# A change to a kernel

A Trainium2 kernel in raw Bass. Each change is traced through the code before it is run; then its result is given, and at the end why.

## The inputs

From the reference program:

~~~python
kernel_name = 'mk_prb_d1_jaxref_r8_52fa06'
_drawn_inputs = setup_inputs
def setup_inputs(seed: int=0):
    np.random.seed(seed)
    _w = jnp.asarray
    def _L0_attn_setup():
        import jax, jax.numpy as jnp
        import numpy as np
        BATCH, SEQ, EMBED = (8, 128, 256)
        HEADS, LATENT = (16, 64)
        HEAD_DIM = EMBED // HEADS
        NOPE = HEAD_DIM // 4
        ROPE_D = HEAD_DIM - NOPE
        THETA = 10000.0
        def _rope_tables(seq_len):
            freqs = 1.0 / THETA ** (jnp.arange(0, ROPE_D, 2, dtype=jnp.float32) / ROPE_D)
            emb = jnp.arange(seq_len, dtype=jnp.float32)[:, None] * freqs[None, :]
            return (jnp.cos(emb), jnp.sin(emb))
        def _apply_rope(x, cos, sin):
            xe, xo = (x[..., ::2], x[..., 1::2])
            return jnp.concatenate([xe * cos - xo * sin, xo * cos + xe * sin], axis=-1)
        key = jax.random.key(seed)
        ks = jax.random.split(key, 5)
        x = jax.random.normal(ks[0], (BATCH, SEQ, EMBED), jnp.float32)
        Wq = jax.random.normal(ks[1], (EMBED, EMBED), jnp.float32) * 0.02
        Wkv_down = jax.random.normal(ks[2], (EMBED, LATENT), jnp.float32) * 0.02
        Wk_up = jax.random.normal(ks[3], (LATENT, EMBED), jnp.float32) * 0.02
        Wv_up = jax.random.normal(ks[4], (LATENT, EMBED), jnp.float32) * 0.02
        return {'x': x, 'Wq': Wq, 'Wkv_down': Wkv_down, 'Wk_up': Wk_up, 'Wv_up': Wv_up}
    _L0_attn_in = _L0_attn_setup()
    def _L0_ffn_setup():
        import jax, jax.numpy as jnp
        import numpy as np
        BLOCK = 128
        MAXVAL = 448.0
        def _quant_dequant(x_flat):
            xb = x_flat.reshape(-1, BLOCK)
            s = jnp.max(jnp.abs(xb), axis=1, keepdims=True) / MAXVAL
            q = (xb / s).astype(jnp.float8_e4m3fn)
            return (q.astype(jnp.float32) * s).reshape(x_flat.shape)
        key = jax.random.key(seed)
        k1, k2 = jax.random.split(key)
        B, T, D, OUT = (4, 512, 256, 256)
        x = jax.random.normal(k1, (B, T, D), dtype=jnp.float32)
        limit = float(np.sqrt(6.0 / (D + OUT)))
        weight = jax.random.uniform(k2, (OUT, D), minval=-limit, maxval=limit, dtype=jnp.float32)
        return {'x': x, 'weight': weight}
    _L0_ffn_in = _L0_ffn_setup()
    _d = {'L0_attn_x': _L0_attn_in['x'], 'L0_attn_Wq': _L0_attn_in['Wq'], 'L0_attn_Wkv_down': _L0_attn_in['Wkv_down'], 'L0_attn_Wk_up': _L0_attn_in['Wk_up'], 'L0_attn_Wv_up': _L0_attn_in['Wv_up'], 'L0_ffn_weight': _L0_ffn_in['weight']}
    _x0 = _d['L0_attn_x']
    _d['L0_attn_x'] = jax.random.normal(jax.random.fold_in(jax.random.key(seed), 1), (2, 1024, 256), dtype=_x0.dtype)
    del _x0
    return _d
def setup_inputs(seed=0):
    import zlib
    import numpy as np
    out = dict(_drawn_inputs(seed))
    spreads = {}
    factors = {'L0_attn_Wq': 8.0, 'L0_attn_Wkv_down': 8.0, 'L0_attn_Wk_up': 8.0, 'L0_attn_Wv_up': 8.0}
    for name, (base, spread) in spreads.items():
        noise = np.random.default_rng([zlib.crc32(name.encode()), seed]).standard_normal(out[name].shape)
        drawn = base * np.exp(spread * noise) if base else spread * noise
        out[name] = jnp.asarray(drawn.astype(out[name].dtype))
    for name, factor in factors.items():
        out[name] = (out[name] * factor).astype(out[name].dtype)
    return out
~~~

## The kernel

This version passes the check below. Parts that the changes do not touch are left out, as marked.

~~~python
from contextlib import ExitStack
import concourse.bass as bass
from concourse import mybir
ALU = mybir.AluOpType
ACT = mybir.ActivationFunctionType
AX = mybir.AxisListType
F32 = mybir.dt.float32
BF16 = mybir.dt.bfloat16
U32 = mybir.dt.uint32
P = 128
BATCH, SEQ, EMBED = 2, 1024, 256
HEADS, LATENT = 16, 64
HEAD_DIM = EMBED // HEADS
# ... lines 14 to 18 left out
TILES = BATCH * SEQ // P
SEQ_TILES = SEQ // P
CHUNK = 512
CT = CHUNK // P
CHUNKS = BATCH * SEQ // CHUNK
CPB = SEQ // CHUNK
HG = 4
GROUPS = BATCH * HEADS // HG
GPB = HEADS // HG
HALF = HEAD_DIM // 2
EH = EMBED // P
PARTS = 3
Q_SLOTS = [0, 0, 0, 1, 1, 2]
K_SLOTS = [0, 1, 2, 0, 1, 0]
SPLIT_ROWS = len(Q_SLOTS) * HEAD_DIM
ALL_ROWS = SPLIT_ROWS + 2
VC = 32
QBLOCK = 128
FP8_MAX = 448.0
FP8_LEAST_NORMAL = 2.0 ** -6
ROUND_3_BITS = 1.5 * 2.0 ** 20
# ... lines 40 to 43 left out
BANKS_S = list(range(NS))
BANKS_T = list(range(NS, NS + NT))
BANKS_O = [NS + NT, NS + NT + 1]
# ... lines 47 to 52 stand in the diff
    units += [[(h, i, j, 1) for h in range(HG)] for i, j in ((0, 0), (4, 4), (2, 2), (6, 6))]
    return units
QUADS = [
# ... lines 56 to 65 left out
UNITS = max_units()
NQ = len(QUADS)
HALF_FIRST = [0, 2]
HALF_LAST = [3, 8]
def diagonals(q):
    out, col = [], 0
    for _, j, q0, n in QUADS[q]:
        if q0 == j:
            out.append(col)
        col += n * P
# ... lines 76 to 130 stand in the diff
    at = {e: n for n, e in enumerate(order)}
    assert len(at) == len(order)
    filling, fillings, turn = {}, [0] * 8, {"s": 0, "t": 0, "a": 0}
    def take(key, kind, banks):
        b = banks[turn[kind] % len(banks)]
        turn[kind] += 1
        filling[key] = (b, fillings[b])
        fillings[b] += 1
    for e in order:
        if e[0] == "s":
            take(e, "s", BANKS_S)
        elif e[0] == "t":
            take(e, "t", BANKS_T)
        elif e[0] == "pv":
            for half in range(2):
                if e[2] == HALF_LAST[half]:
# ... lines 147 to 164 stand in the diff
    with ExitStack() as ctx:
        def sb(name, shape, dt=F32):
            return ctx.enter_context(nc.sbuf_tensor(name, shape, dt))
        def sem(name):
            return ctx.enter_context(nc.semaphore(name))
        xs = sb("xs", [P, TILES, EMBED])
        wq_sb = sb("wq_sb", [P, EH, EMBED])
        wkd_sb = sb("wkd_sb", [P, EH, LATENT])
        wku_sb = sb("wku_sb", [LATENT, EMBED])
        wv_sb = sb("wv_sb", [LATENT, EMBED])
        w_sb = sb("w_sb", [P, EH, EMBED])
        cos_sb = sb("cos_sb", [P, SEQ])
        sin_sb = sb("sin_sb", [P, SEQ])
        ident = sb("ident", [P, P])
        ident_bf = sb("ident_bf", [P, P], BF16)
        mask_bf = sb("mask_bf", [P, 4, P], BF16)
        stats = sb("stats", [P, CT, 6])
        moments = sb("moments", [P, TILES, 2])
        variance = sb("variance", [P, TILES])
        deviation = sb("deviation", [P, TILES])
        rstd = sb("rstd", [P, TILES])
        newton = sb("newton", [P, TILES])
# ... lines 187 to 195 stand in the diff
        kt = sb("kt", [ALL_ROWS, KQ_SLOTS, HG, SEQ], BF16)
        block_max = sb("block_max", [P, 2, HG, SEQ_TILES, SEQ_TILES])
        neg_max = sb("neg_max", [P, HG * SEQ_TILES])
        shift_parts = sb("shift_parts", [P, 2 * HG * SEQ_TILES], BF16)
        shift_t = sb("shift_t", [2 * HG * SEQ_TILES, P], BF16)
        probs = sb("probs", [P, PR, HG, CHUNK])
        o_sb = sb("o_sb", [P, 2, CHUNK])
        inv_sum = sb("inv_sum", [P, 2, CT, HG])
        attn = sb("attn", [P, 2, CT, HG, HEAD_DIM])
# ... lines 205 to 214 stand in the diff
        bank_drained = [sem(f"bank_drained{b}") for b in range(8)]
        x_loaded = [sem(f"x_loaded{c}") for c in range(CHUNKS)]
        w_loaded = sem("w_loaded")
        wffn_loaded = sem("wffn_loaded")
        tables_loaded = sem("tables_loaded")
        consts_set = sem("consts_set")
        psum_cleared = sem("psum_cleared")
        dve_chain = sem("dve_chain")
        pool_chain = sem("pool_chain")
        var_ready = sem("var_ready")
        dev_ready = sem("dev_ready")
        xn_ready = sem("xn_ready")
        rotated_ready = sem("rotated_ready")
        part1_ready = sem("part1_ready")
        rest_ready = sem("rest_ready")
        part2_ready = sem("part2_ready")
        part3_ready = sem("part3_ready")
        parts_stored = [sem(f"parts_stored{k}") for k in range(2)]
        kq_loaded = [sem(f"kq_loaded{k}") for k in range(KQ_SLOTS)]
        shift_split = sem("shift_split")
        shift_placed = sem("shift_placed")
        probs_zeroed = sem("probs_zeroed")
        pv_done = sem("pv_done")
        attn_added = sem("attn_added")
# ... lines 239 to 244 stand in the diff
            return ps[:, filling[key][0], :]
        def wait_filled(eng, key):
            b, n = filling[key]
            eng.wait_ge(bank_filled[b], n + 1)
        def wait_free(eng, key):
            b, n = filling[key]
            if n:
                eng.wait_ge(bank_drained[b], n)
        def wait_drained(eng, key):
            b, n = filling[key]
            eng.wait_ge(bank_drained[b], n + 1)
        def filled(ins, key):
# ... lines 257 to 315 stand in the diff
                    sp.dma_start(out[b].rearrange("(t p) e -> p t e", p=P),
                                 xs[:, b * SEQ_TILES:(b + 1) * SEQ_TILES, :]).then_inc(out_stored, 16)
                    outs += 16
            sp.wait_ge(out_stored, outs)
        @block.gpsimd
        def _(pool):
            chain = [0]
            def link(ins):
                chain[0] += 1
                ins.then_inc(pool_chain, 1)
                pool.wait_ge(pool_chain, chain[0])
# ... lines 327 to 330 left out
            link(nc.gpsimd.memset(kt[SPLIT_ROWS:ALL_ROWS, :, :, :].rearrange("p a b n -> p (a b n)").bitcast(F32),
                                  TWO_BF16_ONES))
            for m in (ident, ident_bf):
                nc.gpsimd.affine_select(out=m[:, :], in_=m[:, :], compare_op=ALU.not_equal, fill=1.0,
                                        base=0, pattern=[[-1, P]], channel_multiplier=1)
# ... lines 336 to 354 stand in the diff
                    wait_drained(pool, ("t", g, q, HG - 1))
                    for n, col in enumerate(DIAGONALS[q]):
                        v = probs[:, quads[g, q] % PR, :, col:col + P]
                        ins = nc.gpsimd.affine_select(out=v, in_=v, compare_op=ALU.is_ge, fill=0.0, base=0,
                                                      pattern=[[0, HG], [1, P]], channel_multiplier=-1)
                    ins.then_inc(probs_zeroed, 1)
                elif e[0] == "ot":
                    _, g, half = e
                    b, h0 = g // GPB, (g % GPB) * HG
                    t0 = b * SEQ_TILES + half * CT
                    wait_drained(pool, e)
                    for pair in range(2):
                        key = ("ffn", t0 // CT, pair)
                        if at[key] < at[e]:
                            wait_drained(pool, key)
                    dst = xs[:, t0:t0 + CT, h0 * HEAD_DIM:(h0 + HG) * HEAD_DIM]
                    src = attn[:, half, :, :, :].rearrange("p t h d -> p t (h d)")
# ... lines 372 to 402 stand in the diff
                                         ACT.Sqrt).then_inc(dev_ready, 1)
                elif e[0] == "xt":
                    _, c, eh = e
                    wait_filled(act, e)
                    if c >= 2:
                        wait_filled(act, ("proj", 0, c - 2, 1))
                    drained(nc.scalar.activation(xnt[:, c % 2, eh, :], bank(e), ACT.Copy), e)
                elif e[0] == "v":
                    _, c, pair = e
# ... lines 412 to 415 left out
                    drained(nc.scalar.activation(v_sb[:, c // CPB, t0:t0 + 2, :, 0:HEAD_DIM],
                                                 bank(e).rearrange("p (t h d) -> p t h d", t=2, h=HEADS),
                                                 ACT.Copy), e)
                elif e[0] == "part1":
                    n = split_count[e[1:]]
# ... lines 421 to 438 stand in the diff
                    wait_filled(act, e)
                    if h == 0 and n >= PR:
                        act.wait_ge(pv_done, n - PR + 1)
                    drained(nc.scalar.activation(probs[:, n % PR, h, :], bank(e), ACT.Exp, scale=SCALE), e)
                elif e[0] == "oev":
                    _, g, half = e
                    key = ("o", g, half)
                    act.wait_ge(pv_done, pv_count[g, HALF_LAST[half]])
                    drained(nc.scalar.activation(o_sb[:, half, :], bank(key), ACT.Copy), key)
# ... lines 448 to 461 stand in the diff
            def link(ins):
                chain[0] += 1
                ins.then_inc(dve_chain, 1)
                dve.wait_ge(dve_chain, chain[0])
            nc.vector.memset(block_max[:, :, :, :, :], LOWEST)
            for b in BANKS_O:
# ... lines 468 to 474 stand in the diff
                    for t in range(CT):
                        ins = nc.vector.bn_stats(stats[:, t, :], xs[:, c * CT + t, :])
                    link(ins)
                    for t in range(CT):
                        ins = nc.vector.bn_aggr(moments[:, c * CT + t, :], stats[:, t, :])
# ... lines 480 to 485 stand in the diff
                    link(nc.vector.tensor_tensor(newton[:, cs], newton[:, cs], variance[:, cs], ALU.mult))
                    link(nc.vector.tensor_scalar(newton[:, cs], newton[:, cs], -0.5, 1.5, ALU.mult, ALU.add))
                    link(nc.vector.tensor_tensor(rstd[:, cs], rstd[:, cs], newton[:, cs], ALU.mult))
                    for t in range(c * CT, (c + 1) * CT):
# ... lines 490 to 492 left out
                elif e[0] == "ckv":
                    wait_filled(dve, e)
                    if e[1] >= 2:
                        wait_filled(dve, ("proj", 1, e[1] - 2, 1))
# ... lines 497 to 523 stand in the diff
                    unit = UNITS[u]
                    h, i, j, n = unit[0]
                    wait_filled(dve, e)
                    to = block_max[:, g % 2, h:h + len(unit), i, j:j + n]
                    drained(nc.vector.tensor_reduce(
                        to, bank(e).rearrange("p (h j n) -> p h j n", h=len(unit), n=P), axis=AX.X, op=ALU.max), e)
                elif e[0] == "max":
# ... lines 531 to 536 left out
                    if g:
                        key = ("shift", g - 1)
                        dve.wait_ge(bank_filled[filling[key][0]], filling[key][1] + 1)
                    link(nc.vector.tensor_copy(shift_parts[:, 0:m], neg_max[:, :]))
                    nc.vector.tensor_tensor(shift_parts[:, m:2 * m], neg_max[:, :], shift_parts[:, 0:m],
                                            ALU.subtract).then_inc(shift_split, 1)
                elif e[0] == "ot":
                    _, g, half = e
                    wait_filled(dve, e)
                    if g:
                        dve.wait_ge(attn_added, ot_count[g - 1, half])
                    o = bank(e).rearrange("p (t h d) -> p t h d", t=CT, h=HG)
                    link(nc.vector.reciprocal(inv_sum[:, half, :, :], o[:, :, :, HEAD_DIM]))
                    ins = nc.vector.tensor_tensor(
                        attn[:, half, :, :, :], o[:, :, :, 0:HEAD_DIM],
                        inv_sum[:, half, :, :].unsqueeze(3).to_broadcast([P, CT, HG, HEAD_DIM]), ALU.mult)
# ... lines 553 to 559 stand in the diff
                        dve.wait_ge(dequantized, quant_count[c] - 1)
                    link(nc.vector.tensor_reduce(amax[:, 0:n], src, axis=AX.X, op=ALU.max,
# ... lines 562 to 573 stand in the diff
                    wait_filled(dve, e)
                    v = xs[:, t0:t0 + 2, :]
                    earlier = [k for k in ot_count if (k[0] // GPB, k[1]) == (c // CPB, c % CPB)
                               and at[("ot",) + k] < at[e]]
                    if earlier:
                        dve.wait_ge(attn_added, max(ot_count[k] for k in earlier))
                    ins = nc.vector.tensor_tensor(v, bank(e).rearrange("p (t n) -> p t n", t=2), v, ALU.add)
                    drained(ins, e)
        @block.tensor
        def _(pe):
            pe.wait_ge(consts_set, 1)
            pe.wait_ge(psum_cleared, 1)
            for e in order:
                if e[0] == "xt":
                    _, c, eh = e
                    pe.wait_ge(xn_ready, chunk_count[c])
# ... lines 590 to 594 left out
                elif e[0] == "ckv":
                    c = e[1]
                    for eh in range(EH):
                        wait_drained(pe, ("xt", c, eh))
                    if c == 0:
                        pe.wait_ge(w_loaded, 64)
                    wait_free(pe, e)
                    for eh in range(EH):
                        ins = nc.tensor.matmul(bank(e)[0:LATENT, :], wkd_sb[:, eh, :], xnt[:, c % 2, eh, :],
# ... lines 604 to 622 stand in the diff
                    wait_free(pe, e)
                    for t in range(2):
                        tok = (2 * pair + t) * P
                        ins = nc.tensor.matmul(bank(e)[:, t * EMBED:(t + 1) * EMBED], ckvt[:, c % 2, tok:tok + P],
                                               wv_sb[:, :], start=True, stop=True)
                    filled(ins, e)
                elif e[0] == "s":
                    _, g, u = e
                    if u == 0:
                        pe.wait_ge(kq_loaded[g % KQ_SLOTS], 16 * 12 * (g // KQ_SLOTS + 1))
                    wait_free(pe, e)
                    unit, k = UNITS[u], g % KQ_SLOTS
# ... lines 635 to 658 left out
                elif e[0] == "t":
                    _, g, q, h = e
                    if q == 0 and h == 0:
                        pe.wait_ge(shift_placed, 32 * (g + 1))
# ... lines 663 to 669 left out
                elif e[0] == "pv":
                    _, g, q = e
                    b = g // GPB
                    n = quads[g, q]
                    wait_drained(pe, ("t", g, q, HG - 1))
# ... lines 675 to 680 left out
                    for s, (half, j, q0, w) in enumerate(QUADS[q]):
                        c0 = (q0 - half * CT) * P
# ... lines 683 to 689 left out
                        if s == len(QUADS[q]) - 1:
                            ins.then_inc(pv_done, 1)
                elif e[0] == "ot":
                    _, g, half = e
                    wait_drained(pe, ("o", g, half))
                    wait_free(pe, e)
                    for t in range(CT):
                        ins = nc.tensor.transpose(bank(e)[:, t * P:(t + 1) * P], o_sb[:, half, t * P:(t + 1) * P],
                                                  ident[:, :])
                    filled(ins, e)
                elif e[0] == "xdt":
                    _, c, k = e
# ... lines 702 to 708 stand in the diff
                    wait_free(pe, e)
# ... lines 710 to 716 stand in the diff
                    for k in range(EH):
                        wait_drained(pe, ("xdt", c, k))
                    wait_drained(pe, ("wt",))
                    wait_free(pe, e)
# ... lines 721 to 727 stand in the diff
    import numpy as np
    freqs = np.float32(1.0) / np.power(np.float32(THETA), np.arange(0, ROPE, 2, dtype=np.float32) / np.float32(ROPE))
    angle = freqs.astype(np.float32)[:, None] * np.arange(SEQ, dtype=np.float32)[None, :]
    still = np.zeros((NOPE // 2, SEQ), np.float32)
# ... lines 732 to 737 left out
def kernel(**inputs):
# ... lines 739 to 741 left out
    cos, sin = rope_tables()
# ... lines 743 to 760 left out
~~~

## The check

Each version is built for the chip and then run in the instruction-level simulator with its race detector on. The run must end, and the outputs must be finite and agree with the reference within bounds. A version can fail by a data race, a semaphore race, a deadlock, NaN or inf, wrong values, a read of memory that it has not written, or a refusal by the build. The simulator fills memory that was never written with NaN and refuses most reads of bytes that still belong to an earlier tile. The race detector takes semaphore waits and drains, with what follows from them, as order. Queue order serves between TensorE's matmuls and transposes, except in the row-tile case below; on another engine it does not order a compute instruction's write after an earlier compute instruction's read, whatever the distance. It also counts as data races, when nothing orders them, two engines on one PSUM bank and 32-partition quadrant, reads included; two matmuls from different row tiles of one tiling mode into one bank and quadrant; and two Pool instructions in which different Q7 cores both read or both write the same 16 partitions, the cores being counted from each operand's start partition. A wait on an engine's compute instruction covers its earlier compute instructions. Most reads of SBUF or PSUM bytes last written under another tensor's name are refused, padding included.

## Change 1, to the kernel above

~~~diff
--- before.py
+++ after.py
@@ -47,6 +47,8 @@
 BANKS_A = list(range(NS + NT + 2, NS + NT + 2 + NA))
 KQ_SLOTS = 3
 PR = 3
+LOADS = 6
+LEAD = 2
 def max_units():
     units = [[(h, i, j, 4)] for i, j in ((3, 0), (7, 0), (7, 4), (4, 0), (5, 0), (6, 0)) for h in range(HG)]
     units += [[(h, i, j, 2) for h in (hp, hp + 1)] for i, j in ((1, 0), (2, 0), (5, 4), (6, 4)) for hp in (0, 2)]
@@ -76,55 +78,67 @@
     return out
 DIAGONALS = [diagonals(q) for q in range(NQ)]
 def plan():
-    def front(c):
-        return [[("ln", c), ("xt", c, 0), ("xt", c, 1)], [("ckv", c)],
-                [("proj", 0, c), ("rope", 0, c), ("part1", 0, c)],
-                [("proj", 1, c), ("rest1", 0, c), ("part2", 0, c), ("part3", 0, c), ("rope", 1, c), ("part1", 1, c)],
-                [("v", c, 0), ("rest1", 1, c), ("part2", 1, c), ("part3", 1, c)], [("v", c, 1)]]
-    def ffn(c):
-        return [[("scale", c)], [("quant", c)], [("round", c)], [("xdt", c, 0)], [("xdt", c, 1)],
-                [("ffn", c, 0)], [("ffn", c, 1)]]
-    order = [("ln", 0), ("ln", 1)]
-    for c in range(CPB):
-        for piece in front(c):
-            order += [e for e in piece if e[0] != "ln"]
-    order += [("load", 0), ("load", 1), ("load", 2)]
-    order += [("s", 0, u) for u in range(len(UNITS))] + [("max", 0), ("shift", 0)]
-    side = []
-    for c in range(CPB, CHUNKS):
-        side += front(c)
-    side += [[("scale", "w")], [("quant", "w")], [("round", "w")], [("wt",)]]
-    for c in range(CHUNKS):
-        side += ffn(c)
-    for g in range(GROUPS):
-        left = list(range(len(UNITS))) if g + 1 < GROUPS else []
-        for q in range(NQ):
-            for h in range(HG):
-                if left:
-                    order.append(("s", g + 1, left.pop(0)))
-                order.append(("t", g, q, h))
-            if left and q % 2 == 0:
-                order.append(("s", g + 1, left.pop(0)))
-            if DIAGONALS[q]:
-                order.append(("diag", g, q))
-            if q >= 2:
-                order.append(("pv", g, q - 2))
-            if q - 2 == HALF_LAST[0]:
-                order.append(("oev", g, 0))
-            if q == NQ - 2:
-                order.append(("ot", g, 0))
-                if g + 1 < GROUPS:
-                    order.append(("max", g + 1))
-            if side:
-                order += side.pop(0)
-        if g + 1 < GROUPS:
+    order = [("stats", 0), ("root", 0), ("norm", 0), ("stats", 1), ("root", 1), ("xt", 0, 0), ("xt", 0, 1),
+             ("norm", 1), ("ckv", 0), ("xt", 1, 0), ("xt", 1, 1), ("proj", 0, 0, 0), ("proj", 0, 0, 1),
+             ("rope", 0, 0), ("proj", 1, 0, 0), ("proj", 1, 0, 1), ("part1", 0, 0), ("rope", 1, 0), ("ckv", 1),
+             ("rest", 0, 0), ("part1", 1, 0), ("part2", 0, 0), ("proj", 0, 1, 0), ("rest", 1, 0), ("proj", 0, 1, 1),
+             ("part3", 0, 0), ("part2", 1, 0), ("rope", 0, 1), ("proj", 1, 1, 0), ("part1", 0, 1), ("proj", 1, 1, 1),
+             ("part3", 1, 0), ("rope", 1, 1), ("rest", 0, 1), ("part1", 1, 1), ("part2", 0, 1), ("v", 0, 0),
+             ("rest", 1, 1), ("part3", 0, 1), ("part2", 1, 1), ("part3", 1, 1)]
+    order += [("load", 0, n) for n in range(LOADS)]
+    order += [(k, c) for c in range(CPB, CHUNKS) for k in ("stats", "root", "norm")]
+    order += [("v", 0, 1), ("v", 1, 0), ("v", 1, 1)]
+    order += [("load", g, n) for g in (1, 2) for n in range(LOADS)]
+    jobs = []
+    for n, c in enumerate(range(CPB, CHUNKS)):
+        jobs.append((8 * n, [
+            [("xt", c, 0)], [("xt", c, 1)], [("ckv", c)], [("proj", 0, c, 0)], [("proj", 0, c, 1)],
+            [("rope", 0, c), ("proj", 1, c, 0)], [("part1", 0, c), ("proj", 1, c, 1)],
+            [("rest", 0, c), ("rope", 1, c)], [("part2", 0, c), ("v", c, 0)], [("part3", 0, c), ("part1", 1, c)],
+            [("v", c, 1), ("rest", 1, c)], [("part2", 1, c)], [("part3", 1, c)]]))
+    for n, c in enumerate(["w"] + list(range(CHUNKS))):
+        jobs.append((20 + 6 * n, [[("scale", c)], [("quant", c)], [("expo", c)], [("round", c)], [("dequant", c)], []] + (
+            [[("wt",)]] if c == "w" else [[("xdt", c, 0), ("xdt", c, 1)], [("ffn", c, 0)], [("ffn", c, 1)]])))
+    side = [[e for start, pieces in jobs if start <= n < start + len(pieces) for e in pieces[n - start]]
+            for n in range(max(start + len(pieces) for start, pieces in jobs))]
+    maxima = [(g, u) for g in range(GROUPS) for u in range(len(UNITS))]
+    for n in range(len(UNITS) + LEAD * HG):
+        order.append(("s",) + maxima.pop(0))
+        if n % 5 == 4:
+            order += side.pop(0)
+        if n == len(UNITS) - 1:
+            order.append(("max", 0))
+        if n == len(UNITS) + 1:
+            order.append(("shift", 0))
+    steps = [(g, q) for g in range(GROUPS) for q in range(NQ)]
+    for n, (g, q) in enumerate(steps):
+        for h in range(HG):
+            if maxima:
+                order.append(("s",) + maxima.pop(0))
+            order.append(("t", g, q, h))
+            if h == 1 and n >= 2:
+                order.append(("pv",) + steps[n - 2])
+                if steps[n - 2][1] in HALF_LAST:
+                    order.append(("oev", steps[n - 2][0], HALF_LAST.index(steps[n - 2][1])))
+        if DIAGONALS[q]:
+            order.append(("diag", g, q))
+        if q < LOADS and KQ_SLOTS <= g - 1 + KQ_SLOTS < GROUPS and g - 1 + KQ_SLOTS != GPB:
+            order.append(("load", g - 1 + KQ_SLOTS, q))
+        if q == NQ - LEAD - 1 and g + 1 < GROUPS:
+            order.append(("max", g + 1))
+        if q == NQ - LEAD and g + 1 < GROUPS:
             order.append(("shift", g + 1))
-        order += [("pv", g, NQ - 2), ("pv", g, NQ - 1), ("oev", g, 1), ("ot", g, 1)]
-        if g + KQ_SLOTS < GROUPS:
-            order.append(("load", g + KQ_SLOTS))
-        if (g + 1) % GPB == 0:
-            order.append(("out", g // GPB))
-    assert not side
+        if n >= 3 and steps[n - 3][1] in HALF_LAST:
+            order.append(("ot", steps[n - 3][0], HALF_LAST.index(steps[n - 3][1])))
+            if steps[n - 3] == (GPB - 1, NQ - 1):
+                order.append(("out", 0))
+        elif side:
+            order += side[0]
+            if ("part3", 1, CHUNKS - 1) in side.pop(0):
+                order += [("load", GPB, n) for n in range(LOADS)]
+    assert not side and not maxima
+    g = GROUPS - 1
+    order += [("pv", g, NQ - 2), ("pv", g, NQ - 1), ("oev", g, 1), ("ot", g, 1), ("out", 1)]
     return order
 def build(nc, x, wq, wkd, wku, wv, wffn, cos, sin, out):
     order = plan()
@@ -147,18 +161,15 @@
                     b = BANKS_O[half]
                     filling["o", e[1], half] = (b, fillings[b])
                     fillings[b] += 1
-        elif e[0] == "proj":
-            take(e + (0,), "a", BANKS_A)
-            take(e + (1,), "a", BANKS_A)
-        elif e[0] in ("xt", "ckv", "v", "shift", "ot", "xdt", "ffn", "wt"):
+        elif e[0] in ("proj", "xt", "ckv", "v", "shift", "ot", "xdt", "ffn", "wt"):
             take(e, "a", BANKS_A)
     ring = {e: n for n, e in enumerate(e for e in order if e[0] == "t")}
     quads = {e[1:3]: n // HG for e, n in ring.items()}
     diag_count = {e[1:]: n + 1 for n, e in enumerate(e for e in order if e[0] == "diag")}
     pv_count = {e[1:]: n + 1 for n, e in enumerate(e for e in order if e[0] == "pv")}
     ot_count = {e[1:]: n + 1 for n, e in enumerate(e for e in order if e[0] == "ot")}
-    split_count = {e[1:]: n + 1 for n, e in enumerate(e for e in order if e[0] == "proj")}
-    chunk_count = {e[1]: n + 1 for n, e in enumerate(e for e in order if e[0] == "ln")}
+    split_count = {e[1:3]: n + 1 for n, e in enumerate(e for e in order if e[0] == "proj" and e[3] == 0)}
+    chunk_count = {e[1]: n + 1 for n, e in enumerate(e for e in order if e[0] == "stats")}
     quant_count = {e[1]: n + 1 for n, e in enumerate(e for e in order if e[0] == "scale")}
     ffn_count = {e[1:]: n + 1 for n, e in enumerate(e for e in order if e[0] == "ffn")}
     xdt_count = {e[1:]: n + 1 for n, e in enumerate(e for e in order if e[0] == "xdt")}
@@ -187,9 +198,9 @@
         xn = sb("xn", [P, TILES, EMBED])
         xnt = sb("xnt", [P, 2, EH, CHUNK])
         ckvt = sb("ckvt", [LATENT, 2, CHUNK])
-        rope_products = sb("rope_products", [P, 4, CHUNK])
-        rotated = sb("rotated", [P, 2, CHUNK])
-        rest = sb("rest", [P, 2, CHUNK])
+        rope_products = sb("rope_products", [P, 2, 4, CHUNK])
+        rotated = sb("rotated", [P, 2, 2, CHUNK])
+        rest = sb("rest", [P, 2, 2, CHUNK])
         parts = sb("parts", [P, 2, PARTS, 2, CHUNK], BF16)
         v_sb = sb("v_sb", [P, BATCH, SEQ_TILES, HEADS, 17])
         qt = sb("qt", [ALL_ROWS, KQ_SLOTS, HG, SEQ], BF16)
@@ -205,10 +216,8 @@
         amax = sb("amax", [P, 8])
         qscale = sb("qscale", [P, 8])
         qinv = sb("qinv", [P, 8])
-        qx = sb("qx", [P, 8, QBLOCK])
         qexp = sb("qexp", [P, 8, QBLOCK])
-        xdt = sb("xdt", [P, EH, CHUNK])
-        wt = sb("wt", [P, EH, EMBED])
+        wt = wq_sb
         ps = ctx.enter_context(nc.psum_tensor("ps", [P, 8, 512], F32))
         scratch = nc.dram_tensor("split_scratch", [2, BATCH, PARTS, 2, P, SEQ], BF16).ap()
         bank_filled = [sem(f"bank_filled{b}") for b in range(8)]
@@ -239,6 +248,7 @@
         scales_ready = sem("scales_ready")
         scaled_ready = sem("scaled_ready")
         exponents_ready = sem("exponents_ready")
+        rounded = sem("rounded")
         dequantized = sem("dequantized")
         out_stored = sem("out_stored")
         def bank(key):
@@ -257,59 +267,61 @@
             ins.then_inc(bank_filled[filling[key][0]], 1)
         def drained(ins, key):
             ins.then_inc(bank_drained[filling[key][0]], 1)
-        def quant_source(c):
+        def quant_blocks(c):
             if c == "w":
                 return w_sb[:, :, :].rearrange("p a (k f) -> p (a k) f", f=QBLOCK), EH * EMBED // QBLOCK
             return (xn[:, c * CT:(c + 1) * CT, :].rearrange("p a (k f) -> p (a k) f", f=QBLOCK),
                     CT * EMBED // QBLOCK)
+        def rotate(eng, unit, e):
+            n = split_count[e[1:]]
+            products, to = rope_products[:, n % 2, :, :], rotated[:, n % 2, :, :]
+            wait_drained(eng, ("proj",) + e[1:] + (1,))
+            if n > 2:
+                eng.wait_ge(rest_ready, n - 2)
+            unit.tensor_tensor(to[:, 0, :], products[:, 0, :], products[:, 3, :], ALU.subtract)
+            unit.tensor_tensor(to[:, 1, :], products[:, 2, :], products[:, 1, :], ALU.add).then_inc(rotated_ready, 1)
         block = ctx.enter_context(nc.Block())
         @block.sync
         def _(sp):
             xv = x.rearrange("b (t p) e -> p (b t) e", p=P)
-            sp.dma_start(xs[:, 0:CT, :], xv[:, 0:CT, :]).then_inc(x_loaded[0], 16)
+            def load_x(c):
+                sp.dma_start(xs[:, c * CT:(c + 1) * CT, :], xv[:, c * CT:(c + 1) * CT, :]).then_inc(x_loaded[c], 16)
+            load_x(0)
             sp.dma_start(wkd_sb[:, :, :], wkd.rearrange("(a p) n -> p a n", p=P)).then_inc(w_loaded, 16)
+            load_x(1)
             sp.dma_start(wq_sb[:, :, :], wq.rearrange("(a p) n -> p a n", p=P)).then_inc(w_loaded, 16)
             sp.dma_start(wku_sb[:, :], wku).then_inc(w_loaded, 16)
             sp.dma_start(wv_sb[:, :], wv).then_inc(w_loaded, 16)
-            for row in range(HALF):
-                for dst, src in ((cos_sb, cos), (sin_sb, sin)):
-                    sp.dma_start(dst[row * HEADS:(row + 1) * HEADS, :],
-                                 src[row:row + 1, :].partition_broadcast(HEADS)).then_inc(tables_loaded, 16)
-            for c in range(1, CHUNKS):
-                sp.dma_start(xs[:, c * CT:(c + 1) * CT, :], xv[:, c * CT:(c + 1) * CT, :]).then_inc(x_loaded[c], 16)
+            for dst, src in ((cos_sb, cos), (sin_sb, sin)):
+                rows = bass.AP(src.tensor, src.offset, [[SEQ, HALF], [0, HEADS], [1, SEQ]])
+                sp.dma_start(dst[:, :], rows).then_inc(tables_loaded, 16)
+            for c in range(2, CHUNKS):
+                load_x(c)
             sp.dma_start(w_sb[:, :, :], wffn.rearrange("(a p) n -> p a n", p=P)).then_inc(wffn_loaded, 16)
             outs = 0
             for e in order:
-                if e[0] == "part3":
+                if e[0] in ("part1", "part2", "part3"):
                     _, t, c = e
-                    n = split_count[t, c]
+                    n, part = split_count[t, c], int(e[0][-1]) - 1
                     b, c0 = c // CPB, (c % CPB) * CHUNK
-                    sp.wait_ge(part3_ready, n)
-                    for part in range(PARTS):
-                        sp.dma_start(scratch[t, b, part, :, :, c0:c0 + CHUNK].rearrange("a p n -> p a n"),
-                                     parts[:, n % 2, part, :, :]).then_inc(parts_stored[n % 2], 16)
+                    sp.wait_ge((part1_ready, part2_ready, part3_ready)[part], n)
+                    sp.dma_start(scratch[t, b, part, :, :, c0:c0 + CHUNK].rearrange("a p n -> p a n"),
+                                 parts[:, n % 2, part, :, :]).then_inc(parts_stored[n % 2], 16)
                 elif e[0] == "load":
-                    g = e[1]
+                    _, g, portion = e
                     b, h0 = g // GPB, (g % GPB) * HG
-                    for k in range(2):
-                        sp.wait_ge(parts_stored[k], 16 * PARTS * CPB * (b + 1))
-                    if g >= KQ_SLOTS:
-                        sp.wait_ge(pv_done, pv_count[g - KQ_SLOTS, NQ - 1])
+                    if portion == 0:
+                        for k in range(2):
+                            sp.wait_ge(parts_stored[k], 16 * PARTS * CPB * (b + 1))
+                        if g >= KQ_SLOTS:
+                            wait_filled(sp, ("t", g - KQ_SLOTS, NQ - 1, HG - 1))
                     for t, (dst, slots) in enumerate(((qt, Q_SLOTS), (kt, K_SLOTS))):
                         rows = scratch[t, b].rearrange("s a (d h) n -> (s a d) (h n)", h=HEADS)
-                        for s, part in enumerate(slots):
-                            sp.dma_start(dst[s * HEAD_DIM:(s + 1) * HEAD_DIM, g % KQ_SLOTS, :, :]
-                                         .rearrange("p h n -> p (h n)"),
-                                         rows[part * HEAD_DIM:(part + 1) * HEAD_DIM, h0 * SEQ:(h0 + HG) * SEQ])\
-                              .then_inc(kq_loaded[g % KQ_SLOTS], 16)
-                elif e[0] == "shift":
-                    g = e[1]
-                    wait_drained(sp, e)
-                    n = HG * SEQ_TILES
-                    for part in range(2):
-                        row = SPLIT_ROWS + part
-                        sp.dma_start(qt[row:row + 1, g % KQ_SLOTS, :, :].rearrange("p h (i n) -> p (h i) n", n=P),
-                                     shift_t[part * n:(part + 1) * n, :]).then_inc(shift_placed, 16)
+                        part = slots[portion]
+                        sp.dma_start(dst[portion * HEAD_DIM:(portion + 1) * HEAD_DIM, g % KQ_SLOTS, :, :]
+                                     .rearrange("p h n -> p (h n)"),
+                                     rows[part * HEAD_DIM:(part + 1) * HEAD_DIM, h0 * SEQ:(h0 + HG) * SEQ])\
+                          .then_inc(kq_loaded[g % KQ_SLOTS], 16)
                 elif e[0] == "out":
                     b = e[1]
                     sp.wait_ge(attn_added, ot_count[(b + 1) * GPB - 1, 1])
@@ -336,19 +348,12 @@
             nc.gpsimd.affine_select(out=mask_bf[:, :, :], in_=mask_bf[:, :, :], compare_op=ALU.is_ge, fill=MASKED,
                                     base=0, pattern=[[0, 4], [-1, P]], channel_multiplier=1).then_inc(consts_set, 1)
             for e in order:
-                if e[0] == "rope":
-                    n = split_count[e[1:]]
-                    wait_drained(pool, ("proj",) + e[1:] + (1,))
-                    if n > 1:
-                        pool.wait_ge(rest_ready, n - 1)
-                    nc.gpsimd.tensor_tensor(rotated[:, 0, :], rope_products[:, 0, :], rope_products[:, 3, :],
-                                            ALU.subtract)
-                    nc.gpsimd.tensor_tensor(rotated[:, 1, :], rope_products[:, 2, :], rope_products[:, 1, :],
-                                            ALU.add).then_inc(rotated_ready, 1)
+                if e[0] == "rope" and e[2] >= CPB:
+                    rotate(pool, nc.gpsimd, e)
                 elif e[0] == "part3":
                     n = split_count[e[1:]]
                     pool.wait_ge(part2_ready, n)
-                    nc.gpsimd.tensor_tensor(parts[:, n % 2, 2, :, :], rest[:, :, :], parts[:, n % 2, 1, :, :],
+                    nc.gpsimd.tensor_tensor(parts[:, n % 2, 2, :, :], rest[:, n % 2, :, :], parts[:, n % 2, 1, :, :],
                                             ALU.subtract).then_inc(part3_ready, 1)
                 elif e[0] == "diag":
                     _, g, q = e
@@ -372,31 +377,27 @@
                     nc.gpsimd.tensor_tensor(dst, dst, src, ALU.add).then_inc(attn_added, 1)
                 elif e[0] == "quant":
                     c = e[1]
-                    src, n = quant_source(c)
+                    v, n = quant_blocks(c)
                     pool.wait_ge(scales_ready, quant_count[c])
-                    for key in at:
-                        if key[0] in ("xdt", "wt") and at[key] < at[e]:
-                            before = key
-                    if quant_count[c] > 1:
-                        wait_filled(pool, before)
-                    nc.gpsimd.tensor_tensor(qx[:, 0:n, :], src,
+                    nc.gpsimd.tensor_tensor(v, v,
                                             qinv[:, 0:n].unsqueeze(2).to_broadcast([P, n, QBLOCK]),
                                             ALU.mult).then_inc(scaled_ready, 1)
                 elif e[0] == "round":
                     c = e[1]
-                    _, n = quant_source(c)
+                    v, n = quant_blocks(c)
                     pool.wait_ge(exponents_ready, quant_count[c])
-                    link(nc.gpsimd.tensor_scalar(qexp[:, 0:n, :], qexp[:, 0:n, :], FP8_LEAST_NORMAL, ROUND_3_BITS,
-                                                 ALU.max, ALU.mult))
-                    link(nc.gpsimd.tensor_tensor(qx[:, 0:n, :], qx[:, 0:n, :], qexp[:, 0:n, :], ALU.add))
-                    link(nc.gpsimd.tensor_tensor(qx[:, 0:n, :], qx[:, 0:n, :], qexp[:, 0:n, :], ALU.subtract))
-                    nc.gpsimd.tensor_tensor(qx[:, 0:n, :], qx[:, 0:n, :],
-                                            qscale[:, 0:n].unsqueeze(2).to_broadcast([P, n, QBLOCK]),
+                    link(nc.gpsimd.tensor_tensor(v, v, qexp[:, 0:n, :], ALU.add))
+                    nc.gpsimd.tensor_tensor(v, v, qexp[:, 0:n, :], ALU.subtract).then_inc(rounded, 1)
+                elif e[0] == "dequant":
+                    c = e[1]
+                    v, n = quant_blocks(c)
+                    pool.wait_ge(rounded, quant_count[c])
+                    nc.gpsimd.tensor_tensor(v, v, qscale[:, 0:n].unsqueeze(2).to_broadcast([P, n, QBLOCK]),
                                             ALU.mult).then_inc(dequantized, 1)
         @block.scalar
         def _(act):
             for e in order:
-                if e[0] == "ln":
+                if e[0] == "root":
                     c = e[1]
                     act.wait_ge(var_ready, chunk_count[c])
                     nc.scalar.activation(deviation[:, c * CT:(c + 1) * CT], variance[:, c * CT:(c + 1) * CT],
@@ -421,18 +422,24 @@
                     act.wait_ge(rotated_ready, n)
                     if n > 2:
                         act.wait_ge(parts_stored[n % 2], 16 * PARTS * ((n - 1) // 2))
-                    nc.scalar.activation(parts[:, n % 2, 0, :, :], rotated[:, :, :], ACT.Copy)\
+                    nc.scalar.activation(parts[:, n % 2, 0, :, :], rotated[:, n % 2, :, :], ACT.Copy)\
                         .then_inc(part1_ready, 1)
                 elif e[0] == "part2":
                     n = split_count[e[1:]]
                     act.wait_ge(rest_ready, n)
-                    nc.scalar.activation(parts[:, n % 2, 1, :, :], rest[:, :, :], ACT.Copy).then_inc(part2_ready, 1)
+                    nc.scalar.activation(parts[:, n % 2, 1, :, :], rest[:, n % 2, :, :], ACT.Copy).then_inc(part2_ready, 1)
                 elif e[0] == "shift":
                     wait_filled(act, e)
                     if e[1]:
                         act.wait_ge(shift_placed, 32 * e[1])
                     n = 2 * HG * SEQ_TILES
                     drained(nc.scalar.activation(shift_t[:, :], bank(e)[0:n, 0:P // 2].bitcast(BF16), ACT.Copy), e)
+                    g, n = e[1], HG * SEQ_TILES
+                    wait_drained(act, e)
+                    for part in range(2):
+                        row = SPLIT_ROWS + part
+                        act.dma_start(qt[row:row + 1, g % KQ_SLOTS, :, :].rearrange("p h (i n) -> p (h i) n", n=P),
+                                      shift_t[part * n:(part + 1) * n, :]).then_inc(shift_placed, 16)
                 elif e[0] == "t":
                     _, g, q, h = e
                     n = quads[g, q]
@@ -448,14 +455,13 @@
                 elif e[0] in ("xdt", "wt"):
                     wait_filled(act, e)
                     if e[0] == "wt":
+                        wait_filled(act, ("proj", 0, CHUNKS - 1, 1))
                         drained(nc.scalar.activation(wt[:, :, :], bank(e).rearrange("p (a n) -> p a n", a=EH),
                                                      ACT.Copy), e)
                     else:
                         c, k = e[1:]
-                        if k == 0 and c > 0:
-                            key = ("ffn", c - 1, 1)
-                            act.wait_ge(bank_filled[filling[key][0]], filling[key][1] + 1)
-                        drained(nc.scalar.activation(xdt[:, k, :], bank(e), ACT.Copy), e)
+                        wait_filled(act, ("proj", 0, c + 2, 1) if c < 2 else ("ffn", c - 2, 1))
+                        drained(nc.scalar.activation(xnt[:, c % 2, k, :], bank(e), ACT.Copy), e)
         @block.vector
         def _(dve):
             chain = [0]
@@ -468,7 +474,7 @@
                 ins = nc.vector.memset(ps[:, b, :], 0.0)
             ins.then_inc(psum_cleared, 1)
             for e in order:
-                if e[0] == "ln":
+                if e[0] == "stats":
                     c = e[1]
                     cs = slice(c * CT, (c + 1) * CT)
                     dve.wait_ge(x_loaded[c], 16)
@@ -480,6 +486,9 @@
                     link(ins)
                     ins = nc.vector.tensor_scalar_add(variance[:, cs], moments[:, cs, 1], LN_EPS)
                     ins.then_inc(var_ready, 1)
+                elif e[0] == "norm":
+                    c = e[1]
+                    cs = slice(c * CT, (c + 1) * CT)
                     dve.wait_ge(dev_ready, chunk_count[c])
                     link(nc.vector.reciprocal(rstd[:, cs], deviation[:, cs]))
                     link(nc.vector.tensor_tensor(newton[:, cs], rstd[:, cs], rstd[:, cs], ALU.mult))
@@ -497,27 +506,26 @@
                         wait_filled(dve, ("v", e[1] - 2, 1))
                     drained(nc.vector.tensor_copy(ckvt[:, e[1] % 2, :], bank(e)[0:LATENT, :]), e)
                 elif e[0] == "proj":
-                    _, t, c = e
+                    _, t, c, ab = e
                     n = split_count[t, c]
                     c0 = (c % CPB) * CHUNK
                     if n == 1:
-                        dve.wait_ge(tables_loaded, 16 * 2 * HALF)
-                    else:
-                        dve.wait_ge(rotated_ready, n - 1)
-                    for ab in range(2):
-                        key = e + (ab,)
-                        wait_filled(dve, key)
-                        nc.vector.tensor_tensor(rope_products[:, 2 * ab, :], bank(key), cos_sb[:, c0:c0 + CHUNK],
-                                                ALU.mult)
-                        ins = nc.vector.tensor_tensor(rope_products[:, 2 * ab + 1, :], bank(key),
-                                                      sin_sb[:, c0:c0 + CHUNK], ALU.mult)
-                        drained(ins, key)
-                elif e[0] == "rest1":
+                        dve.wait_ge(tables_loaded, 16 * 2)
+                    if n > 2 and ab == 0:
+                        dve.wait_ge(rotated_ready, n - 2)
+                    wait_filled(dve, e)
+                    nc.vector.tensor_tensor(rope_products[:, n % 2, 2 * ab, :], bank(e), cos_sb[:, c0:c0 + CHUNK],
+                                            ALU.mult)
+                    drained(nc.vector.tensor_tensor(rope_products[:, n % 2, 2 * ab + 1, :], bank(e),
+                                                    sin_sb[:, c0:c0 + CHUNK], ALU.mult), e)
+                elif e[0] == "rope" and e[2] < CPB:
+                    rotate(dve, nc.vector, e)
+                elif e[0] == "rest":
                     n = split_count[e[1:]]
                     dve.wait_ge(part1_ready, n)
-                    if n > 1:
-                        dve.wait_ge(part3_ready, n - 1)
-                    nc.vector.tensor_tensor(rest[:, :, :], rotated[:, :, :], parts[:, n % 2, 0, :, :],
+                    if n > 2:
+                        dve.wait_ge(part3_ready, n - 2)
+                    nc.vector.tensor_tensor(rest[:, n % 2, :, :], rotated[:, n % 2, :, :], parts[:, n % 2, 0, :, :],
                                             ALU.subtract).then_inc(rest_ready, 1)
                 elif e[0] == "s":
                     _, g, u = e
@@ -553,7 +561,7 @@
                     drained(ins, e)
                 elif e[0] == "scale":
                     c = e[1]
-                    src, n = quant_source(c)
+                    src, n = quant_blocks(c)
                     if c == "w":
                         dve.wait_ge(wffn_loaded, 16)
                     if quant_count[c] > 1:
@@ -562,12 +570,14 @@
                                                  apply_absolute_value=True))
                     link(nc.vector.tensor_scalar(qscale[:, 0:n], amax[:, 0:n], 1.0 / FP8_MAX, None, ALU.mult))
                     nc.vector.reciprocal(qinv[:, 0:n], qscale[:, 0:n]).then_inc(scales_ready, 1)
-                elif e[0] == "quant":
-                    c = e[1]
-                    _, n = quant_source(c)
+                elif e[0] == "expo":
+                    c = e[1]
+                    v, n = quant_blocks(c)
                     dve.wait_ge(scaled_ready, quant_count[c])
-                    nc.vector.tensor_scalar(qexp[:, 0:n, :].bitcast(U32), qx[:, 0:n, :].bitcast(U32), 0x7F800000,
-                                            None, ALU.bitwise_and).then_inc(exponents_ready, 1)
+                    link(nc.vector.tensor_scalar(qexp[:, 0:n, :].bitcast(U32), v.bitcast(U32), 0x7F800000,
+                                                 None, ALU.bitwise_and))
+                    nc.vector.tensor_scalar(qexp[:, 0:n, :], qexp[:, 0:n, :], FP8_LEAST_NORMAL, ROUND_3_BITS,
+                                            ALU.max, ALU.mult).then_inc(exponents_ready, 1)
                 elif e[0] == "ffn":
                     _, c, pair = e
                     t0 = c * CT + 2 * pair
@@ -604,19 +614,17 @@
                                                start=(eh == 0), stop=(eh == EH - 1))
                     filled(ins, e)
                 elif e[0] == "proj":
-                    _, t, c = e
-                    for ab in range(2):
-                        key = e + (ab,)
-                        wait_free(pe, key)
-                        if t == 0:
-                            for eh in range(EH):
-                                ins = nc.tensor.matmul(bank(key), wq_sb[:, eh, ab * P:(ab + 1) * P],
-                                                       xnt[:, c % 2, eh, :], start=(eh == 0), stop=(eh == EH - 1))
-                        else:
-                            wait_drained(pe, ("ckv", c))
-                            ins = nc.tensor.matmul(bank(key), wku_sb[:, ab * P:(ab + 1) * P], ckvt[:, c % 2, :],
-                                                   start=True, stop=True)
-                        filled(ins, key)
+                    _, t, c, ab = e
+                    wait_free(pe, e)
+                    if t == 0:
+                        for eh in range(EH):
+                            ins = nc.tensor.matmul(bank(e), wq_sb[:, eh, ab * P:(ab + 1) * P],
+                                                   xnt[:, c % 2, eh, :], start=(eh == 0), stop=(eh == EH - 1))
+                    else:
+                        wait_drained(pe, ("ckv", c))
+                        ins = nc.tensor.matmul(bank(e), wku_sb[:, ab * P:(ab + 1) * P], ckvt[:, c % 2, :],
+                                               start=True, stop=True)
+                    filled(ins, e)
                 elif e[0] == "v":
                     _, c, pair = e
                     wait_drained(pe, ("ckv", c))
@@ -702,7 +710,7 @@
                     pe.wait_ge(dequantized, quant_count[c])
                     wait_free(pe, e)
                     for t in range(CT):
-                        ins = nc.tensor.transpose(bank(e)[:, t * P:(t + 1) * P], qx[:, 2 * t + k, :], ident[:, :])
+                        ins = nc.tensor.transpose(bank(e)[:, t * P:(t + 1) * P], xn[:, c * CT + t, k * P:(k + 1) * P], ident[:, :])
                     filled(ins, e)
                 elif e[0] == "wt":
                     pe.wait_ge(dequantized, quant_count["w"])
@@ -710,7 +718,7 @@
                     for k in range(EH):
                         for a in range(EH):
                             ins = nc.tensor.transpose(bank(e)[:, (k * EH + a) * P:(k * EH + a + 1) * P],
-                                                      qx[:, a * EH + k, :], ident[:, :])
+                                                      w_sb[:, a, k * P:(k + 1) * P], ident[:, :])
                     filled(ins, e)
                 elif e[0] == "ffn":
                     _, c, pair = e
@@ -721,7 +729,7 @@
                     for t in range(2):
                         tok = (2 * pair + t) * P
                         for k in range(EH):
-                            ins = nc.tensor.matmul(bank(e)[:, t * EMBED:(t + 1) * EMBED], xdt[:, k, tok:tok + P],
+                            ins = nc.tensor.matmul(bank(e)[:, t * EMBED:(t + 1) * EMBED], xnt[:, c % 2, k, tok:tok + P],
                                                    wt[:, k, :], start=(k == 0), stop=(k == EH - 1))
                     filled(ins, e)
 def rope_tables():
~~~

### Trace

1. Hunks in order:
 - Constants: `LOADS`, `LEAD`.
 - `plan()` is rewritten: finer events and a new interleaving.
 - `filling`: `proj` takes one bank per event; `split_count` and `chunk_count` have new keys.
 - Buffers: `rope_products`, `rotated`, `rest` doubled; `qx` and `xdt` gone; `wt = wq_sb`.
 - Semaphore `rounded`; helper `rotate`.
 - SP: table loads, stores and loads split per part and portion; the shift DMAs leave SP.
 - Pool: late `rope`, quantization in place, `dequant`.
 - ACT: `root`, the shift DMAs, `xdt` copies into `xnt`.
 - DVE: `stats`/`norm`, `proj` per half, early `rope`, `rest`, `expo`.
 - PE: reads `xn`, `w_sb`, `xnt`.

2. Space, bytes per partition. `xs` to `newton` is 33504; `xn` 16384 and `xnt` 8192 make 58080; `ckvt` 4096 makes 62176; rope, rotated and rest (16384+8192+8192) make 94944; `parts` 12288 makes 107232; `v_sb` 17408 makes 124640; `qt` and `kt` 49152 make 173792; `block_max`, `neg_max`, `shift_parts`, `shift_t` 2560 make 176352; `probs` 24576 makes 200928; `o_sb`, `inv_sum`, `attn` 6272 make 207200; quant scalars 96 and `qexp` 4096 make 211392. The Trainium skill gives about 208 KiB usable, 212992. About 1600 bytes remain.

3. Does double buffering order rope? With n from `split_count`, (0,0)=1, (1,0)=2, (0,1)=3, (1,1)=4. `proj` n=3 waits `rotated_ready` >= 1 before rewriting slot 1. `rotate` n=3 waits `rest_ready` >= 1, and rest 1 itself waited `part1_ready` 1, so both readers of `rotated` slot 1 are past. `rest` n=3 waits `part3_ready` >= 1, which follows `part2_ready` 1. Closed by those three waits.

4. Do DVE and Pool both increment `rotated_ready` unordered? DVE gives increments 1 to 4, Pool 5 to 8. Pool's n=5 waits `wait_drained(eng, ("proj",) + e[1:] + (1,))`, a DVE instruction later than DVE's fourth rope. A wait on an engine's compute instruction covers its earlier compute instructions, so increment 5 follows 4.

5. Stores: part1 n=3 waits `parts_stored[1]` >= 48, the three DMAs of n=1. `load` portion 0 waits 96 for batch 0 and 192 for batch 1. Each load is 6 portions times 2 DMAs, 192 in all, matching `16 * 12`. A slot's reuse waits `("t", g - 3, NQ - 1, HG - 1)` filled, which on TensorE comes after every s and t of that group.

6. Shift on ACT: `wait_drained(act, e)` stands between the copy into `shift_t` and the DMAs; the next copy waits `shift_placed` 32*g. The rows of slot g%3 were read by t of group g-3, earlier on PE than the shift transpose that ACT waits for. Bf16 to bf16 on the ACT queue is a plain HWDGE copy. Nothing open.

7. Quantization in place: Pool overwrites `xn` chunk c after `scales_ready`; DVE's earlier `ckv` drain had waited for PE, past the xt transposes. `expo` waits `scaled_ready`, `round` waits `exponents_ready`, `dequant` waits `rounded`, PE waits `dequantized`. `xdt` into `xnt[c % 2]` waits proj(0,c+2,1) for c=0,1 and ffn(c-2,1) after. `wt` over `wq_sb` waits proj(0,3,1). All these closed.

8. The table loads use a three-level source `[[SEQ, HALF], [0, HEADS], [1, SEQ]]` against a [128,1024] destination; the element counts agree at 131072. Whether the builder takes the different ranks is not settled by the printed lines. `tables_loaded` 32 matches two DMAs.

9. Where do the ffn events land relative to `out`? The 36 causal tile pairs per head over 4 heads in units of 4 give 36 units; quads of four tiles give NQ=9, matching `HALF_LAST = [3, 8]`. The prologue has 44 turns and pops `side` at n=4,9,...,39: eight pops, indices 0 to 7.
 In the main loop a pop occurs unless `steps[n - 3][1] in HALF_LAST`, so n=6,11,15,20,24,29,33,38 skip. From n=0 to 38 that is 39-8=31 pops, indices 8 to 38. Index 39 goes at n=39.

10. Jobs start at `20 + 6 * n`: "w" 20, chunk 0 at 26, chunk 1 at 32. Nine pieces each, with xdt at +6, ffn at +7 and +8. Chunk 0's ffn events are indices 33 and 34, popped at n=31 and 32, before ot(3,0) at n=33. Chunk 1's are indices 39 and 40, popped at n=39 and 40. But `steps[35] == (GPB - 1, NQ - 1)` puts ot(3,1) and `("out", 0)` at n=38. So chunk 1's ffn follows the store of batch 0 in the order.

11. Does a wait still hold the store back? SP's `out` has only `sp.wait_ge(attn_added, ot_count[(b + 1) * GPB - 1, 1])`, directly followed by the DMA from `xs[:, b * SEQ_TILES:(b + 1) * SEQ_TILES, :]`, tiles 0 to 7. The ffn cover came through Pool's ot, which has `if at[key] < at[e]: wait_drained(pool, key)`. For ot(3,1) the keys are ("ffn",1,0) and ("ffn",1,1), both later, so neither wait is emitted.

12. Does DVE wait for the store? For ffn(1,*), `earlier` includes (3,1), so DVE waits `attn_added` for that same increment, then writes `xs` tiles 4,5 and 6,7. `out_stored` is waited only by SP at the end. DVE's write and the DMA's read of tiles 4 to 7 both start from one event with no order between them. The stored batch 0 may also lack the second chunk's ffn term.

13. In the old plan one piece was popped per quad, 36 by the end of group 3, and ffn(1) sat among the first 30, so Pool's wait existed. For batch 1, ffn(3,1) is index 52, popped at n=55, well before ot(7,1); that side holds.

14. Rank: no earlier certain failure was found; space fits and the order is followable by each engine. The race on `xs` between the `out` 0 DMA and DVE's ffn(1) add is present on every schedule, because no wait joins them; wrong values would be its consequence at the end. The forecast is a data race. The main doubt is the build's view of the broadcast source.

Verdict before the run: it fails with a data race (chance of passing: 5 in 100).

### Result

The version failed with a data race.

~~~text
RaceCondition: Single-core race (core 0)
WRITE(xs) without proper synchronization with prior op READ(xs) that updates out_stored to 16, but this WRITE only waited on out_stored >= 0. The prior op is SDMA packets on HWDGE queue of SP (qSPDynamicHW) engines 0,1,2,3,4,5,6,7,8,9,10,11,12,13,14,15 (#113 on engine 0).
Prior Instruction I-208 :  SP DMACopy wait:S[attn_added]>=8 out=[dt.float32@out_set:[[256, 128], [32768, 8], [1, 256]]] in=[dt.float32@xs_set:[[4096, 128], [256, 8], [1, 256]]] queue=qSPDynamicHW mode=Copy oob_is_err=True cce_op=AluOpType.bypass single_packet=False ant_dge_precooked=True  update:S[out_stored]+=16
Current Instruction I-2050 : DVE TensorTensor wait:S[attn_added]>=8 out=[dt.float32@xs_set+1024:[[4096, 128], [1, 512]]] in=[dt.float32@ps_set+3072:[[4096, 128], [1, 512]], dt.float32@xs_set+1024:[[4096, 128], [1, 512]]] op=AluOpType.add  update:S[bank_drained6]++1
~~~

## Trying a fix

Steps 10 to 12 found it. I-208 is the batch 0 store; I-2050, writing `xs_set+1024` (tiles 4 and 5), is ("ffn", 1, 0); both wait only `attn_added` >= 8. The repair must place ("out", 0) after ("ffn", 1, 1) and make SP wait for its drain.

~~~diff
--- before.py
+++ after.py
@@ -131,8 +131,8 @@
         if n >= 3 and steps[n - 3][1] in HALF_LAST:
             order.append(("ot", steps[n - 3][0], HALF_LAST.index(steps[n - 3][1])))
-            if steps[n - 3] == (GPB - 1, NQ - 1):
-                order.append(("out", 0))
         elif side:
             order += side[0]
+            if ("ffn", CPB - 1, 1) in side[0]:
+                order.append(("out", 0))
             if ("part3", 1, CHUNKS - 1) in side.pop(0):
                 order += [("load", GPB, n) for n in range(LOADS)]
@@ -326,4 +326,5 @@
                     b = e[1]
                     sp.wait_ge(attn_added, ot_count[(b + 1) * GPB - 1, 1])
+                    wait_drained(sp, ("ffn", (b + 1) * CPB - 1, 1))
                     sp.dma_start(out[b].rearrange("(t p) e -> p t e", p=P),
                                  xs[:, b * SEQ_TILES:(b + 1) * SEQ_TILES, :]).then_inc(out_stored, 16)
~~~

The drain of `("ffn", 1, 1)` covers DVE's earlier adds, and `attn_added` covers Pool's, so the store reads finished tiles. It now stands at n=40; SP may block there, but group 6's scores start at n=43 and no earlier event needs load (6, 5), so no deadlock follows. Later drains of that bank follow the counted one through `wait_free`. No space changes. The remaining doubt is a second fault in the half of the run after I-2050. Chance of passing: 87 in 100.

The patched version passed the check.

The run confirms the cause; the patched version was not run on a chip. The patch cures the fault. Two phrases of the try are wrong: "both wait only" misses DVE's `wait_filled(dve, e)`, and "must place" asks too much, since the SP wait alone orders the store. The move only keeps loads (6, 3) and (6, 4) ahead of it. For batch 1 the wait repeats Pool's; no other place needs mending.

## Why change 1 failed

The deciding rule, from the Trainium skill, is that engines run in parallel and are ordered only by semaphores. Before the change, Pool's `if at[key] < at[e]` held for both ffn events of the chunk, so its last add, and with it the store, came after them. A chip would be harmed: the store could carry chunk 1 without, or with part of, its ffn term (not run).

The trace in hindsight. The forecast before the first run was right, for the right cause; steps 9 to 12 decided it.

Step 10 is partly false: "Nine pieces each" includes the "w" job, which has 7 (six plus `("wt",)`); chunks have 9, so the ffn indices stand. Step 1's "new keys" is also false: `split_count` is still keyed by (t, c) and `chunk_count` by c; only the events they count changed. The 211392 bytes, index 33 at n=31 and index 52 at n=55 recount correctly.

Step 9's NQ=9 rested on left-out `QUADS` lines, inferred from 36/4. Step 8's doubt is settled: the version built and ran to the race, so the builder took the broadcast source, and the pass of the patched version shows its values within bounds. Step 12's missing ffn term was not seen in a run; the race stopped it.

To carry over. When a reordering moves events, check every wait emitted only under a test such as `at[key] < at[e]`, and confirm that a store still waits for each last writer of the bytes it reads.
